# A change to a kernel

A Trainium2 kernel in raw Bass. Each change is traced through the code before it is run; then its result is given, and at the end why.

## The inputs

From the reference program:

~~~python
kernel_name = 'mk_conv_seq_d1_conv_nhwc512_08b3f2'
_drawn_inputs = setup_inputs
def setup_inputs(seed: int = 0):
    np.random.seed(seed)
    _w = jnp.asarray
    def _rec_inputs():
        import jax
        import jax.numpy as jnp
        _gk = jax.random.key(seed)
        x = 7.22e-05 + 1 * jax.random.normal(jax.random.fold_in(_gk, 1), (16, 32, 32, 512), jnp.float32)
        return x
    x = _rec_inputs()
    def _L0_conv_setup():
        import jax, jax.numpy as jnp
        import numpy as np
        CH = 512
        HEADS = 8
        HEAD_CH = 64
        HIDDEN = HEADS * HEAD_CH
        GROUPS = 32
        EPS = 1e-05
        def group_norm(x, scale, offset):
            b, h, w, c = x.shape
            xg = x.reshape(b, h, w, GROUPS, c // GROUPS)
            mean = jnp.mean(xg, axis=(1, 2, 4), keepdims=True)
            var = jnp.var(xg, axis=(1, 2, 4), keepdims=True)
            xg = (xg - mean) * jax.lax.rsqrt(var + EPS)
            return xg.reshape(b, h, w, c) * scale + offset
        key = jax.random.key(seed)
        ks = jax.random.split(key, 6)
        x = jax.random.normal(ks[0], (16, 32, 32, CH), dtype=jnp.float32)
        gn_scale = jnp.ones((CH,), dtype=jnp.float32)
        gn_offset = jnp.zeros((CH,), dtype=jnp.float32)
        w_qkv = jax.random.normal(ks[1], (CH, 3 * HIDDEN), dtype=jnp.float32) * 0.02
        w_out = jax.random.normal(ks[2], (HIDDEN, CH), dtype=jnp.float32) * 0.02
        b_out = jax.random.normal(ks[3], (CH,), dtype=jnp.float32) * 0.02
        return {'x': x, 'gn_scale': gn_scale, 'gn_offset': gn_offset, 'w_qkv': w_qkv, 'w_out': w_out, 'b_out': b_out}
    _L0_conv_all = _L0_conv_setup()
    _L0_conv_in = {k: v for k, v in _L0_conv_all.items() if k in ('gn_scale', 'gn_offset', 'w_qkv', 'w_out', 'b_out', )}
    del _L0_conv_all
    return {
        "x": x,
        "L0_conv_gn_scale": _L0_conv_in["gn_scale"],
        "L0_conv_gn_offset": _L0_conv_in["gn_offset"],
        "L0_conv_w_qkv": _L0_conv_in["w_qkv"],
        "L0_conv_w_out": _L0_conv_in["w_out"],
        "L0_conv_b_out": _L0_conv_in["b_out"],
    }
def setup_inputs(seed=0):
    import zlib
    import numpy as np
    out = dict(_drawn_inputs(seed))
    spreads = {'L0_conv_gn_scale': (1.0, 0.6), 'L0_conv_gn_offset': (0.0, 0.742)}
    factors = {'L0_conv_b_out': 3.014}
    for name, (base, spread) in spreads.items():
        noise = np.random.default_rng([zlib.crc32(name.encode()), seed]).standard_normal(out[name].shape)
        drawn = base * np.exp(spread * noise) if base else spread * noise
        out[name] = jnp.asarray(drawn.astype(out[name].dtype))
    for name, factor in factors.items():
        out[name] = (out[name] * factor).astype(out[name].dtype)
    return out
~~~

## The kernel

This version passes the check below. Parts that the changes do not touch are left out, as marked.

~~~python
import numpy as np
import concourse.bass as bass
from concourse import mybir
from contextlib import ExitStack
F32, F16, I32 = mybir.dt.float32, mybir.dt.float16, mybir.dt.int32
ACT = mybir.ActivationFunctionType
ALU = mybir.AluOpType
AX = mybir.AxisListType
P = 128
B, TOK, CH = 16, 1024, 512
HEADS, HD = 8, 64
GROUP = 16
EPS = 1e-5
CC = CH // P
TB = TOK // P
HALF = 512
VW = 130
LO = HD + 1
UNITS = 64
TOP = 2.0 ** 14
ROWC = 2.0 ** 15
SHIFT_UP = 8 * float(np.log(2.0))
EXPONENT = 0x7F800000
RSQRT_GUESS = float(0x5F3759DF)
NEWTON = 3
# ... lines 26 to 91 stand in the diff
def conv_attention(nc, x, gamma, beta, w_qkv, w_out, b_out, out):
    x_blocks = x.rearrange("b h w c -> (b h w) c").rearrange("(n p) c -> n p c", p=P)
    out_blocks = out.rearrange("b h w c -> (b h w) c").rearrange("(n p) c -> n p c", p=P)
    ctx = ExitStack()
    with ctx:
        def sb(name, shape, dt):
            return ctx.enter_context(nc.sbuf_tensor(name, shape, dt))
        def ps(name, shape, dt):
            return ctx.enter_context(nc.psum_tensor(name, shape, dt))
        def sem(name):
            return ctx.enter_context(nc.semaphore(name))
        ident32 = sb("ident32", [P, P], F32)
        ident16 = sb("ident16", [P, P], F16)
        group_mean = sb("group_mean", [P, P], F32)
# ... lines 106 to 108 left out
        wq = sb("wq", [P, 2, CC, 3 * CH], F16)
        wo = sb("wo", [P, 2, CC, CH], F16)
        red = sb("red", [P, 8], F32)
        top = sb("top", [P, 8], F32)
        pw = sb("pw", [P, 8], F32)
        sc = sb("sc", [P, 8], F32)
        inv = sb("inv", [P, 8], F32)
        tot = sb("tot", [P, 8], F32)
        cns = sb("cns", [P, 4], F32)
# ... lines 118 to 121 left out
        x_in = sb("x_in", [P, 2, CH], F32)
# ... lines 123 to 127 left out
        mv = sb("mv", [P, CC, 2], F32)
        gn = sb("gn", [P, 16, CC], F32)
        gmean, dev, dev2, vd, veps, half_v, three_halves, half_bits, root, a_c, ma_c, b_c, ah, bh, az, bz = (
            gn[:, i, :] for i in range(16))
        nt = sb("nt", [P, 2, CC], F32)
        xn = sb("xn", [P, 2, CC, TOK], F16)
        K1 = sb("K1", [P, 4, TOK], F16)
        K2 = sb("K2", [P, 4, TOK], F16)
        Q1 = sb("Q1", [P, 4, TOK], F16)
        Q2 = sb("Q2", [P, 4, TOK], F16)
        V = sb("V", [P, TB, 10, VW], F16)
        mx = sb("mx", [P, 2, TB, 2], F32)
        mx8 = sb("mx8", [P, TB], F32)
        ms = sb("ms", [P, 2, TB], F16)
# ... lines 142 to 147 left out
        O32 = sb("O32", [P, 2, TB, P], F32)
        OT = sb("OT", [P, 2, CC, TOK], F16)
        res = sb("res", [P, 4, CH], F32)
        w_stage = work[:, :].rearrange("p (c n) -> p c n", c=CC)
        wo_stage = P32[:, :, :].rearrange("p a b -> p (a b)").rearrange("p (c n) -> p c n", c=CC)
        w_abs = xn[:, :, :, :].rearrange("p a c n -> p (a c n)")[:, 0:CC * 3 * CH].rearrange(
# ... lines 154 to 160 stand in the diff
        const_ready = sem("const_ready")
        maxima_in = sem("maxima_in")
        maxima_out = sem("maxima_out")
        setup_step = sem("setup_step")
        bound_in = sem("bound_in")
        bound_out = sem("bound_out")
        setup_done = sem("setup_done")
        x_loaded = [sem(f"x_loaded{i}") for i in range(2)]
        res_loaded = [sem(f"res_loaded{i}") for i in range(4)]
        res_biased = sem("res_biased")
        stored = [sem(f"stored{i}") for i in range(4)]
# ... lines 172 to 177 stand in the diff
        dev_ready = sem("dev_ready")
        guess_ready = sem("guess_ready")
        newton_step = sem("newton_step")
        coef_ready = sem("coef_ready")
        silu_ready = sem("silu_ready")
        xn_f32 = sem("xn_f32")
        xn_hi = sem("xn_hi")
        xn_lo = sem("xn_lo")
        v_moved = sem("v_moved")
        mx8_ready = sem("mx8_ready")
        shift_ready = sem("shift_ready")
        scores_ready = sem("scores_ready")
        exp_done = sem("exp_done")
        lo_dve = sem("lo_dve")
        lo_pool = sem("lo_pool")
        pv_done = sem("pv_done")
        pv_lo_out = sem("pv_lo_out")
        pv_out = sem("pv_out")
        o_normed = sem("o_normed")
        block = ctx.enter_context(nc.Block())
        @block.sync
        def _(sp):
# ... lines 200 to 205 left out
            def load_x(image, t, filled):
                src = x_blocks[bass.ds(sp.snap(image * TB + t), 1)].rearrange("o p c -> p (o c)")
                wait(sp, side_filled, filled)
                sp.dma_start(x_in[:, t % 2, :], src).then_inc(x_loaded[t % 2], 16)
            def load_res(image, t):
                src = x_blocks[bass.ds(sp.snap(image * TB + t), 1)].rearrange("o p c -> p (o c)")
                wait(sp, stored[t % 4], 32 * image + 16 * (t // 4))
                sp.dma_start(res[:, t % 4, :], src).then_inc(res_loaded[t % 4], 16)
            def store(image, t, drained):
                dst = out_blocks[bass.ds(sp.snap(image * TB + t), 1)].rearrange("o p c -> p (o c)")
# ... lines 216 to 222 stand in the diff
                for u in range(16):
                    for use in side_uses(s, u, first, last):
# ... lines 225 to 240 stand in the diff
                for s in (1, 2, 3):
                    step(b, s, now)
                step(b + 1, 0, now)
            now = cnt.later(B - 1)
            for s in (1, 2, 3):
                step(B - 1, s, now, last=True)
# ... lines 247 to 253 stand in the diff
                sp.wait_ge(stored[t], 32 * B)
        @block.gpsimd
        def _(pool):
            nc.gpsimd.memset(ident32[:], 0.0).then_inc(const_ready, 1)
            nc.gpsimd.memset(group_mean[:], 1.0 / GROUP).then_inc(const_ready, 1)
# ... lines 259 to 286 left out
            def low_xn(image, c):
                pool.wait_ge(xn_hi, 4 * image + c + 1)
                nc.gpsimd.tensor_tensor(xn[:, 1, c, :], xT[:, c, :], xn[:, 0, c, :], ALU.subtract
                                        ).then_inc(xn_lo, 1)
            def add_bias(image, t):
                pool.wait_ge(res_loaded[t % 4], 32 * image + 16 * (t // 4) + 16)
                nc.gpsimd.tensor_tensor(res[:, t % 4, :], res[:, t % 4, :], bias[:], ALU.add
                                        ).then_inc(res_biased, 1)
            def low_probs(b, v):
                pool.wait_ge(exp_done, UNITS * b + v + 1)
                wait(pool, pv_done, UNITS * b + v - 3)
                nc.gpsimd.tensor_tensor(Pl[:, v % 4, :], P32[:, v % 2, :], Ph[:, v % 4, :], ALU.subtract
                                        ).then_inc(lo_pool, 1)
            def normalise(b, half):
                pool.wait_ge(pv_out, 16 * b + half + 1)
                pair, hh, q = half // 4 % 4, half // 2 % 2, half % 2
# ... lines 303 to 305 left out
            def step(b, s, first=False, last=False):
                for u in range(16):
                    v = 16 * s + u
                    if v % 2 == 0 and not (first and v == 0):
# ... lines 310 to 321 stand in the diff
            for c in range(CC):
                low_xn(0, c)
            step(0, 0, first=True)
            with pool.Fori(0, B - 1) as b:
# ... lines 326 to 331 left out
            normalise(B - 1, 15)
            for t in range(4, 8):
                add_bias(B - 1, t)
        @block.scalar
# ... lines 336 to 360 stand in the diff
                act.wait_ge(coef_ready, image + 1)
                wait(act, xn_f32, 4 * image + c)
                nc.scalar.activation(z, xT[:, c, :], ACT.Identity, scale=az[:, c:c + 1], bias=bz[:, c:c + 1])
                nc.scalar.activation(th, xT[:, c, :], ACT.Tanh, scale=ah[:, c:c + 1], bias=bh[:, c:c + 1]
                                     ).then_inc(silu_ready, 1)
            def exponentials(b, v):
                act.wait_ge(scores_ready, UNITS * b + v + 1)
                if v % 2 == 0:
                    wait(act, lo_dve, 32 * b + v // 2)
                else:
                    wait(act, lo_pool, 32 * b + v // 2)
                nc.scalar.activation(P32[:, v % 2, :], ST[:, v % 2, :], ACT.Exp, scale=cns[:, 0:1])
                wait(act, pv_done, UNITS * b + v - 3)
                nc.scalar.activation(Ph[:, v % 4, :], ST[:, v % 2, :], ACT.Exp, scale=cns[:, 0:1]
                                     ).then_inc(exp_done, 1)
            def low_sums(b, half):
                act.wait_ge(pv_done, UNITS * b + 4 * half + 4)
                wait(act, pv_out, 16 * b + half - 1)
                nc.scalar.activation(pv_lo[:, half % 2].rearrange("p (a q) d -> p a q d", a=2),
                                     pv_blocks[:, :, :, LO:LO + HD], ACT.Copy).then_inc(pv_lo_out, 1)
# ... lines 381 to 393 stand in the diff
                if use[0] == "var":
                    for c in range(CC):
                        silu_parts(0, c)
            step(0, 0, cnt, first=True)
            with act.Fori(0, B - 1) as b:
                now = cnt.later(b)
# ... lines 400 to 402 left out
            now = cnt.later(B - 1)
# ... lines 404 to 409 left out
        def _(dve):
# ... lines 411 to 436 left out
            nc.vector.tensor_reduce(red[:, 2:3], bound[:], AX.X, ALU.max).then_inc(maxima_in, 1)
# ... lines 438 to 447 left out
            nc.vector.tensor_scalar(bound16[:], bound[:], sc[:, 2:3], None, ALU.mult).then_inc(bound_in, 1)
# ... lines 449 to 451 left out
            scale_of(sc[:, 3:6], inv[:, 3:6], top[:, 3:6])
            then(nc.vector.tensor_scalar(tot[:, 0:3], inv[:, 3:6], inv[:, 0:1], inv[:, 2:3], ALU.mult, ALU.mult))
            then(nc.vector.tensor_scalar(cns[:, 0:1], tot[:, 0:1], tot[:, 1:2], HD ** -0.5, ALU.mult, ALU.mult))
            then(nc.vector.tensor_scalar(cns[:, 1:2], tot[:, 2:3], inv[:, 1:2], None, ALU.mult))
# ... lines 456 to 522 stand in the diff
                    dve.wait_ge(dve_step, n + 2)
# ... lines 524 to 532 stand in the diff
                    dve.wait_ge(dve_step, n + 1)
# ... lines 534 to 541 stand in the diff
                    stats.then_inc(bn_done, 1)
            def aggregate(image):
                for c in range(CC):
                    aggr = nc.vector.bn_aggr(mv[:, c, :], st[:, c, :])
                aggr.then_inc(chan_stats, 1)
                dve.wait_ge(chan_stats, image + 1)
            def coefficients(image):
                n = DVE_STEPS * image + 3
                dve.wait_ge(newton_step, 4 * NEWTON * (image + 1))
                nc.vector.tensor_tensor(a_c, gam[:], root, ALU.mult).then_inc(dve_step, 1)
                dve.wait_ge(dve_step, n + 1)
                nc.vector.tensor_tensor(ma_c, gmean, a_c, ALU.mult).then_inc(dve_step, 1)
                dve.wait_ge(dve_step, n + 2)
                nc.vector.tensor_tensor(b_c, bet[:], ma_c, ALU.subtract).then_inc(dve_step, 1)
                dve.wait_ge(dve_step, n + 3)
                nc.vector.tensor_scalar(ah, a_c, 0.5, None, ALU.mult)
                nc.vector.tensor_scalar(bh, b_c, 0.5, None, ALU.mult).then_inc(dve_step, 1)
# ... lines 559 to 561 left out
            def silu(image, c):
                dve.wait_ge(silu_ready, CC * image + c + 1)
                nc.vector.scalar_tensor_tensor(out=xT[:, c, :], in0=th, scalar=1.0, in1=z,
                                               op0=ALU.add, op1=ALU.mult).then_inc(xn_f32, 1)
                dve.wait_ge(xn_f32, CC * image + c + 1)
                nc.vector.tensor_copy(xn[:, 0, c, :], xT[:, c, :]).then_inc(xn_hi, 1)
            def low_probs(b, v):
                dve.wait_ge(exp_done, UNITS * b + v + 1)
                wait(dve, pv_done, UNITS * b + v - 3)
                nc.vector.tensor_tensor(Pl[:, v % 4, :], P32[:, v % 2, :], Ph[:, v % 4, :], ALU.subtract
                                        ).then_inc(lo_dve, 1)
            def sums(b, half):
                dve.wait_ge(pv_lo_out, 16 * b + half + 1)
                wait(dve, o_normed, 16 * b + half - 1)
                nc.vector.reciprocal(den[:, half % 2, :].rearrange("p (a q) -> p a q", a=2),
                                     pv_blocks[:, :, :, HD])
                nc.vector.tensor_tensor(pv_sum[:, half % 2].rearrange("p (a q) d -> p a q d", a=2),
                                        pv_blocks[:, :, :, 0:HD],
                                        pv_lo[:, half % 2].rearrange("p (a q) d -> p a q d", a=2), ALU.add
# ... lines 581 to 595 stand in the diff
                        move_v(b, cnt)
                    if s == 2 and not last:
# ... lines 598 to 612 stand in the diff
                    dve.wait_ge(bn_done, 1)
                    aggregate(0)
                if use[0] == "var":
# ... lines 616 to 621 stand in the diff
                for s in (1, 2, 3):
                    step(b, s, now)
                step(b + 1, 0, now)
            now = cnt.later(B - 1)
            for s in (1, 2, 3):
# ... lines 627 to 633 stand in the diff
            for i in range(3):
                for c in range(CC):
                    last_mm = nc.tensor.matmul(bound_psum[:, i, :], bound16[:, c:c + 1].to_broadcast([P, P]),
                                               w_abs[:, c, i * CH:(i + 1) * CH], start=(c == 0),
# ... lines 638 to 713 stand in the diff
                    pe.wait_ge(exp_done, UNITS * b + v + 1)
                    if v % 2 == 0:
                        pe.wait_ge(lo_dve, 32 * b + v // 2 + 1)
                    else:
                        pe.wait_ge(lo_pool, 32 * b + v // 2 + 1)
                    if kp == 0:
                        wait(pe, pv_out, 16 * b + v // 4)
                    if v == 0:
                        pe.wait_ge(side_drained, cnt.mark["v"])
                    if v == 48:
                        pe.wait_ge(v_moved, b + 1)
                kb = 2 * kp + i
                for qb in range(4):
                    at = i * HALF + qb * P
# ... lines 728 to 731 left out
                    ins = nc.tensor.matmul(pv_blocks[:, qb // 2, qb % 2, 0:LO], Pl[:, v % 4, at:at + P],
                                           V[:, kb, v_slot(head), 0:LO], start=False, stop=end,
                                           skip_group_check=True)
                if i == 1:
                    ins.then_inc(pv_done, 1)
# ... lines 737 to 758 stand in the diff
                for s in (1, 2, 3):
                    step(b, s, now)
                step(b + 1, 0, now)
            now = cnt.later(B - 1)
# ... lines 763 to 770 left out
def kernel(**inputs):
# ... lines 772 to 775 left out
    for name in _INS:
        a = np.ascontiguousarray(inputs[name])
        arrays[f"in_{name}"] = a
        args.append(nc.dram_tensor(f"in_{name}", a.shape, mybir.dt.from_np(a.dtype), kind="ExternalInput").ap())
    args.append(nc.dram_tensor("out_0", (B, 32, 32, CH), F32, kind="ExternalOutput").ap())
    conv_attention(nc, *args)
    return run(nc, [arrays], core_ids=[0]).results[0]["out_0"]
~~~

## The check

Each version is built for the chip and then run in the instruction-level simulator with its race detector on. The run must end, and the outputs must be finite and agree with the reference within bounds. A version can fail by a data race, a semaphore race, a deadlock, NaN or inf, wrong values, a read of memory that it has not written, or a refusal by the build. The simulator fills memory that was never written with NaN and refuses most reads of bytes that still belong to an earlier tile.

## Change 1, to the kernel above

~~~diff
--- before.py
+++ after.py
@@ -26,66 +26,74 @@
 NORMED_MAX = float(GROUP * TOK) ** 0.5
 Q_SCALE, K_SCALE, V_SCALE = 3, 4, 5
 DVE_STEPS = 7
-MAX_PER_W = [3, 3, 3, 3, 2, 2, 0, 0]
+MAX_PER_W = [3, 2, 3, 2, 3, 2, 1, 0]
 def head_slot(pair, hh):
     return (pair % 2) * 2 + hh
 def rows_of(hh):
     return slice(hh * HD, hh * HD + HD)
 def v_slot(head):
     return head + 2 if head < 6 else head - 6
-def side_uses(step, u, first=False, last=False):
-    uses = []
+def top_uses(step, u, last=False):
     w, hh = u % 8, u // 8
     nxt = (step, 1) if hh == 0 else ((step + 1) % 4, 0)
-    if not (last and step == 3 and hh == 1):
-        done = sum(MAX_PER_W[:w])
-        for i in range(done, done + MAX_PER_W[w]):
-            uses.append(("max", *nxt, i // 2, i % 2))
-        if w == 6:
-            uses += [("shift", *nxt, 0), ("shift", *nxt, 1)]
-    if hh == 0 and w % 2 == 0 and not (last and step == 3):
-        uses.append(("qk", (step + 1) % 4, "qk"[w // 2 % 2], w // 4))
-    if u == 3 and not (first and step == 0):
-        uses += [("ot", (step - 1) % 4, 0), ("ot", (step - 1) % 4, 1)]
+    if last and step == 3 and hh == 1:
+        return []
+    if w == 7:
+        return [("shift", *nxt, 0), ("shift", *nxt, 1)]
+    done = sum(MAX_PER_W[:w])
+    return [("max", *nxt, i // 2, i % 2) for i in range(done, done + MAX_PER_W[w])]
+def side_uses(step, u, first=False, last=False):
+    if u in (0, 2, 4, 6) and not (last and step == 3):
+        return [("qk", (step + 1) % 4, "qk"[u // 2 % 2], u // 4)]
+    if u in (3, 5) and not (first and step == 0):
+        return [("ot", (step - 1) % 4, u // 4)]
     if step == 0 and u >= 8 and not first:
-        uses.append(("out", u - 8))
+        return [("out", u - 8)]
     if step == 1 and u >= 8 and not last:
-        uses.append(("xt", u - 8))
-    if step == 2 and u in (5, 6) and not last:
-        uses.append(("mean",) if u == 5 else ("var",))
+        return [("xt", u - 8)]
+    if step == 2 and u in (7, 8) and not last:
+        return [("mean",) if u == 7 else ("var",)]
     if step == 3 and u >= 8 and not last:
-        uses.append(("v", u - 8))
-    return uses
+        return [("v", u - 8)]
+    return []
+def side_before(step, u, first=False, last=False):
+    if u > 0:
+        return side_uses(step, u - 1, first, last)
+    return side_uses(step - 1, 15, first, last) if step > 0 else [] if first else side_uses(3, 15)
 def image_of(use, b, step):
     if use[0] in ("xt", "mean", "var", "v") or (use[0] == "qk" and step == 3):
         return b + 1
     if use[0] == "out" or (use[0] == "ot" and step == 0):
         return b - 1
     return b
+def image_before(use, b, step, u):
+    return image_of(use, b, step) if u > 0 else image_of(use, b, step - 1) if step > 0 else b
 PROLOGUE = ([("xt", t) for t in range(TB)] + [("mean",), ("var",)]
-            + [("qk", 0, "qk"[i % 2], i // 2) for i in range(4)] + [("v", t) for t in range(TB)]
-            + [("max", 0, 0, i // 2, i % 2) for i in range(16)] + [("shift", 0, 0, 0), ("shift", 0, 0, 1)])
+            + [("qk", 0, "qk"[i % 2], i // 2) for i in range(4)] + [("v", t) for t in range(TB)])
+TOP_PROLOGUE = [("max", 0, 0, i // 2, i % 2) for i in range(16)] + [("shift", 0, 0, 0), ("shift", 0, 0, 1)]
 EPILOGUE = [("ot", 3, 0), ("ot", 3, 1)] + [("out", t) for t in range(TB)]
 IMAGE_USES = [x for s in range(4) for u in range(16) for x in side_uses(s, u)]
-WITH_HI = ("qk", "v", "ot")
+HI_PARTS = {"qk": 2, "v": 1, "ot": 1}
 class Count:
-    PER_IMAGE = {"use": len(IMAGE_USES), "hi": sum(x[0] in WITH_HI for x in IMAGE_USES)}
-    def __init__(self, use=0, hi=0, heads=0, marks=None, bank=0):
-        self.use, self.hi, self.heads, self.bank = use, hi, heads, bank
-        self.mark = dict(marks or {"qk": 0, "shift": 0, "v": 0, "ot": 0})
+    PER_IMAGE = {"side": len(IMAGE_USES), "hi": sum(HI_PARTS.get(x[0], 0) for x in IMAGE_USES),
+                 "top": HEADS * 18, "heads": HEADS}
+    def __init__(self, side=0, hi=0, top=0, heads=0, mark=None):
+        self.side, self.hi, self.top, self.heads = side, hi, top, heads
+        self.mark = dict(mark or {"qk": 0, "v": 0, "ot": 0})
     def passed(self, use):
-        self.use = self.use + 1
-        self.bank = 1 - self.bank
-        if use[0] in WITH_HI:
-            self.hi = self.hi + 1
+        if use[0] in ("max", "shift"):
+            self.top = self.top + 1
+            if use[0] == "shift" and use[3] == 1:
+                self.heads = self.heads + 1
+            return
+        self.side = self.side + 1
+        self.hi = self.hi + HI_PARTS.get(use[0], 0)
         if use[0] in self.mark:
-            self.mark[use[0]] = self.use
-        if use[0] == "shift" and use[3] == 1:
-            self.heads = self.heads + 1
+            self.mark[use[0]] = self.side
     def later(self, images):
-        n = images * self.PER_IMAGE["use"]
-        return Count(self.use + n, self.hi + images * self.PER_IMAGE["hi"], self.heads + images * HEADS,
-                     {kind: at + n for kind, at in self.mark.items()}, self.bank)
+        n = {name: images * per for name, per in self.PER_IMAGE.items()}
+        return Count(self.side + n["side"], self.hi + n["hi"], self.top + n["top"], self.heads + n["heads"],
+                     {kind: at + n["side"] for kind, at in self.mark.items()})
 def wait(eng, sem, count):
     if not isinstance(count, int) or count > 0:
         eng.wait_ge(sem, count)
@@ -154,7 +162,8 @@
             "p (c n) -> p c n", c=CC)
         ST = ps("ST", [P, 2, 2 * HALF], F32)
         PV = ps("PV", [P, 2, 512], F32)
-        SD = ps("SD", [P, 2, 512], F32)
+        SD = ps("SD", [P, 512], F32)
+        TP = ps("TP", [P, 512], F32)
         bound_psum = ST[:, :, :].rearrange("p a (b n) -> p (a b) n", n=512)
         pv_blocks = PV[:, :, 0:2 * (LO + HD)].rearrange("p a (q c) -> p a q c", q=2)
         w_loaded = sem("w_loaded")
@@ -172,6 +181,8 @@
         side_filled = sem("side_filled")
         side_hi = sem("side_hi")
         side_drained = sem("side_drained")
+        top_filled = sem("top_filled")
+        top_drained = sem("top_drained")
         bn_done = sem("bn_done")
         chan_stats = sem("chan_stats")
         dve_step = sem("dve_step")
@@ -216,7 +227,7 @@
                 wait(sp, side_drained, drained)
                 sp.dma_start(dst, res[:, t % 4, :]).then_inc(stored[t % 4], 16)
             def step(b, s, cnt, first=False, last=False):
-                filled = [cnt.use, cnt.use]
+                filled = [cnt.side, cnt.side]
                 if s == 1:
                     for t in range(4):
                         load_res(b, t)
@@ -225,16 +236,16 @@
                         cnt.passed(use)
                         if use[0] == "xt":
                             load_x(b + 1, use[1], filled[use[1]])
-                            filled.append(cnt.use)
+                            filled.append(cnt.side)
                         if use[0] == "out":
-                            store(b - 1, use[1], cnt.use)
+                            store(b - 1, use[1], cnt.side)
                             if use[1] < 4:
                                 load_res(b - 1, use[1] + 4)
             cnt = Count()
             for use in PROLOGUE:
                 cnt.passed(use)
                 if use[0] == "xt":
-                    load_x(0, use[1], cnt.use - 2)
+                    load_x(0, use[1], use[1] - 1)
             step(0, 0, cnt, first=True)
             with sp.Fori(0, B - 1) as b:
                 now = cnt.later(b)
@@ -247,7 +258,7 @@
             for use in EPILOGUE:
                 now.passed(use)
                 if use[0] == "out":
-                    store(B - 1, use[1], now.use)
+                    store(B - 1, use[1], now.side)
                     if use[1] < 4:
                         load_res(B - 1, use[1] + 4)
             for t in range(4):
@@ -310,12 +321,12 @@
                         low_probs(b, v - 1)
                     if v % 4 == 1 and not (first and v == 1):
                         normalise(b, v // 4 - 1)
-                    if s == 2 and u == 6 and not last:
+                    if s == 2 and u == 9 and not last:
                         newton(b + 1)
-                    if s == 2 and 9 <= u < 13 and not last:
-                        low_xn(b + 1, u - 9)
-                    if s == 2 and u >= 12:
-                        add_bias(b, u - 12)
+                    if s == 2 and u >= 12 and not last:
+                        low_xn(b + 1, u - 12)
+                    if s == 3 and u < 4:
+                        add_bias(b, u)
                     if s == 0 and 11 <= u < 15 and not first:
                         add_bias(b - 1, u - 7)
             newton(0)
@@ -336,25 +347,23 @@
         def _(act):
             act.wait_ge(setup_done, 1)
             def side(use, image, cnt):
-                bank = cnt.bank
-                if use[0] in WITH_HI:
-                    act.wait_ge(side_filled, cnt.use + 1)
+                if use[0] in HI_PARTS:
+                    act.wait_ge(side_filled, cnt.side + 1)
                 if use[0] == "qk":
                     _, pair, which, half = use
                     dst, col = (Q1, Q_SCALE) if which == "q" else (K1, K_SCALE)
                     for hh in range(2):
                         r = rows_of(hh)
-                        hi = nc.scalar.activation(dst[r, head_slot(pair, hh), bass.ts(half, HALF)],
-                                                  SD[r, bank, :], ACT.Identity, scale=sc[r, col:col + 1])
-                    hi.then_inc(side_hi, 1)
+                        nc.scalar.activation(dst[r, head_slot(pair, hh), bass.ts(half, HALF)], SD[r, :],
+                                             ACT.Identity, scale=sc[r, col:col + 1]).then_inc(side_hi, 1)
                 if use[0] == "v":
                     wait(act, v_moved, image)
                     nc.scalar.activation(V[:, use[1], 2:10, 0:HD],
-                                         SD[:, bank, :].rearrange("p (h d) -> p h d", d=HD), ACT.Identity,
+                                         SD[:].rearrange("p (h d) -> p h d", d=HD), ACT.Identity,
                                          scale=sc[:, V_SCALE:V_SCALE + 1]).then_inc(side_hi, 1)
                 if use[0] == "ot":
                     _, pair, half = use
-                    nc.scalar.activation(OT[:, 0, pair, bass.ts(half, HALF)], SD[:, bank, :], ACT.Copy
+                    nc.scalar.activation(OT[:, 0, pair, bass.ts(half, HALF)], SD[:], ACT.Copy
                                          ).then_inc(side_hi, 1)
                 cnt.passed(use)
             def silu_parts(image, c):
@@ -381,13 +390,13 @@
             def step(b, s, cnt, first=False, last=False):
                 for u in range(16):
                     v = 16 * s + u
+                    for use in side_before(s, u, first, last):
+                        side(use, image_before(use, b, s, u), cnt)
                     exponentials(b, v)
                     if v % 4 == 1 and not (first and v == 1):
                         low_sums(b, v // 4 - 1)
-                    for use in side_uses(s, u, first, last):
-                        side(use, image_of(use, b, s), cnt)
-                    if s == 2 and 8 <= u < 12 and not last:
-                        silu_parts(b + 1, u - 8)
+                    if s == 2 and 11 <= u < 15 and not last:
+                        silu_parts(b + 1, u - 11)
             cnt = Count()
             for use in PROLOGUE:
                 side(use, 0, cnt)
@@ -456,67 +465,55 @@
             then(nc.vector.reciprocal(cns[:, 2:3], cns[:, 0:1]))
             nc.vector.tensor_scalar(cns[:, 3:4], cns[:, 2:3], SHIFT_UP, None, ALU.mult).then_inc(setup_done, 1)
             dve.wait_ge(setup_done, 1)
-            def side(use, b, image, cnt):
-                kind, bank = use[0], cnt.bank
-                if kind == "shift" and use[3] == 0:
-                    dve.wait_ge(side_drained, cnt.use)
-                    nc.vector.tensor_reduce(mx8[:], mx[:, use[2]], AX.X, ALU.max).then_inc(mx8_ready, 1)
-                    dve.wait_ge(mx8_ready, cnt.heads + 1)
-                    nc.vector.tensor_scalar(ms[:, use[2], :], mx8[:], cns[:, 3:4], -1.0 / (HD * ROWC),
-                                            ALU.subtract, ALU.mult).then_inc(shift_ready, 1)
-                dve.wait_ge(side_filled, cnt.use + 1)
-                if kind in WITH_HI:
+            def side(use, image, cnt):
+                kind = use[0]
+                dve.wait_ge(side_filled, cnt.side + 1)
+                if kind in HI_PARTS:
                     dve.wait_ge(side_hi, cnt.hi + 1)
-                if kind == "max":
-                    _, pair, hh, qb, kh = use
-                    nc.vector.reduce_max(mx[:, hh, qb, kh:kh + 1], SD[:, bank, :], AX.X).then_inc(side_drained, 1)
-                if kind == "shift":
-                    _, pair, hh, half = use
-                    r = rows_of(1 - hh)
-                    nc.vector.tensor_copy(Q2[r, head_slot(pair, hh), bass.ts(half, HALF)], SD[r, bank, :]
-                                          ).then_inc(side_drained, 1)
                 if kind == "qk":
                     _, pair, which, half = use
                     cols = bass.ts(half, HALF)
                     for hh in range(2):
                         r, other, slot = rows_of(hh), rows_of(1 - hh), head_slot(pair, hh)
+                        hi, lo, col = ((Q1[r, slot, cols], Q2[r, slot, cols], Q_SCALE) if which == "q" else
+                                       (K1[r, slot, cols], K1[other, slot, cols], K_SCALE))
+                        if hh == 1:
+                            dve.wait_ge(side_hi, cnt.hi + 2)
+                        low = nc.vector.scalar_tensor_tensor(out=lo, in0=SD[r, :], scalar=sc[r, col:col + 1],
+                                                             in1=hi, op0=ALU.mult, op1=ALU.subtract)
+                    low.then_inc(side_drained, 1)
+                    for hh in range(2):
+                        r, other, slot = rows_of(hh), rows_of(1 - hh), head_slot(pair, hh)
                         if which == "q":
                             nc.vector.tensor_copy(Q1[other, slot, cols], Q1[r, slot, cols])
-                            low = nc.vector.scalar_tensor_tensor(
-                                out=Q2[r, slot, cols], in0=SD[r, bank, :], scalar=sc[r, Q_SCALE:Q_SCALE + 1],
-                                in1=Q1[r, slot, cols], op0=ALU.mult, op1=ALU.subtract)
                         else:
                             nc.vector.tensor_copy(K2[r, slot, cols], K1[r, slot, cols])
-                            low = nc.vector.scalar_tensor_tensor(
-                                out=K1[other, slot, cols], in0=SD[r, bank, :], scalar=sc[r, K_SCALE:K_SCALE + 1],
-                                in1=K1[r, slot, cols], op0=ALU.mult, op1=ALU.subtract)
-                    low.then_inc(side_drained, 1)
                 if kind == "v":
                     wait(dve, v_moved, image)
                     nc.vector.scalar_tensor_tensor(
-                        out=V[:, use[1], 2:10, LO:LO + HD], in0=SD[:, bank, :].rearrange("p (h d) -> p h d", d=HD),
+                        out=V[:, use[1], 2:10, LO:LO + HD], in0=SD[:].rearrange("p (h d) -> p h d", d=HD),
                         scalar=sc[:, V_SCALE:V_SCALE + 1], in1=V[:, use[1], 2:10, 0:HD],
                         op0=ALU.mult, op1=ALU.subtract).then_inc(side_drained, 1)
                 if kind == "ot":
                     _, pair, half = use
                     cols = bass.ts(half, HALF)
-                    nc.vector.tensor_tensor(OT[:, 1, pair, cols], SD[:, bank, :], OT[:, 0, pair, cols],
+                    nc.vector.tensor_tensor(OT[:, 1, pair, cols], SD[:], OT[:, 0, pair, cols],
                                             ALU.subtract).then_inc(side_drained, 1)
                 if kind == "out":
                     dve.wait_ge(res_biased, TB * image + use[1] + 1)
-                    nc.vector.scalar_tensor_tensor(out=res[:, use[1] % 4, :], in0=SD[:, bank, :],
+                    nc.vector.scalar_tensor_tensor(out=res[:, use[1] % 4, :], in0=SD[:],
                                                    scalar=cns[:, 1:2], in1=res[:, use[1] % 4, :],
                                                    op0=ALU.mult, op1=ALU.add).then_inc(side_drained, 1)
                 if kind == "xt":
                     wait(dve, xn_lo, CC * image)
                     wait(dve, xn_hi, CC * image)
                     nc.vector.tensor_copy(xT[:, :, bass.ts(use[1], P)],
-                                          SD[:, bank, :].rearrange("p (c n) -> p c n", c=CC)
+                                          SD[:].rearrange("p (c n) -> p c n", c=CC)
                                           ).then_inc(side_drained, 1)
                 if kind == "mean":
                     n = DVE_STEPS * image
-                    nc.vector.tensor_copy(gmean, SD[:, bank, 0:CC]).then_inc(side_drained, 1)
-                    dve.wait_ge(side_drained, cnt.use + 1)
+                    nc.vector.tensor_copy(gmean, SD[:, 0:CC]).then_inc(side_drained, 1)
+                    dve.wait_ge(side_drained, cnt.side + 1)
                     nc.vector.tensor_tensor(dev, mv[:, :, 0], gmean, ALU.subtract).then_inc(dve_step, 1)
                     dve.wait_ge(dve_step, n + 1)
                     nc.vector.tensor_tensor(dev2, dev, dev, ALU.mult).then_inc(dve_step, 1)
@@ -524,9 +521,9 @@
                     nc.vector.tensor_tensor(vd, dev2, mv[:, :, 1], ALU.add).then_inc(dev_ready, 1)
                 if kind == "var":
                     n = DVE_STEPS * image + 2
-                    nc.vector.tensor_scalar(veps, SD[:, bank, 0:CC], EPS, None, ALU.add
+                    nc.vector.tensor_scalar(veps, SD[:, 0:CC], EPS, None, ALU.add
                                             ).then_inc(side_drained, 1)
-                    dve.wait_ge(side_drained, cnt.use + 1)
+                    dve.wait_ge(side_drained, cnt.side + 1)
                     nc.vector.tensor_scalar(half_v, veps, 0.5, None, ALU.mult)
                     nc.vector.tensor_scalar(half_bits.bitcast(I32), veps.bitcast(I32), 1, None,
                                             ALU.logical_shift_right).then_inc(dve_step, 1)
@@ -534,8 +531,27 @@
                     nc.vector.tensor_scalar(root.bitcast(I32), half_bits.bitcast(I32), -1.0, RSQRT_GUESS,
                                             ALU.mult, ALU.add).then_inc(guess_ready, 1)
                 cnt.passed(use)
+            def shifts(hh, cnt):
+                dve.wait_ge(top_drained, cnt.top)
+                nc.vector.tensor_reduce(mx8[:], mx[:, hh], AX.X, ALU.max).then_inc(mx8_ready, 1)
+                dve.wait_ge(mx8_ready, cnt.heads + 1)
+                nc.vector.tensor_scalar(ms[:, hh, :], mx8[:], cns[:, 3:4], -1.0 / (HD * ROWC),
+                                        ALU.subtract, ALU.mult).then_inc(shift_ready, 1)
+            def top_use(use, cnt):
+                dve.wait_ge(top_filled, cnt.top + 1)
+                if use[0] == "max":
+                    _, pair, hh, qb, kh = use
+                    nc.vector.reduce_max(mx[:, hh, qb, kh:kh + 1], TP[:], AX.X).then_inc(top_drained, 1)
+                else:
+                    _, pair, hh, half = use
+                    r = rows_of(1 - hh)
+                    nc.vector.tensor_copy(Q2[r, head_slot(pair, hh), bass.ts(half, HALF)], TP[r, :]
+                                          ).then_inc(top_drained, 1)
+                cnt.passed(use)
+                if use[0] == "max" and use[3:] == (TB - 1, 1):
+                    shifts(use[2], cnt)
             def channel_stats(image, i, cnt):
-                dve.wait_ge(side_drained, cnt.use)
+                dve.wait_ge(side_drained, cnt.side)
                 c, half = i // 2, i % 2
                 stats = nc.vector.bn_stats(st[:, c, 6 * half:6 * half + 6], xT[:, c, bass.ts(half, HALF)])
                 if i == 7:
@@ -581,15 +597,20 @@
                                         ).then_inc(pv_out, 1)
             def move_v(b, cnt):
                 wait(dve, pv_done, UNITS * b)
-                dve.wait_ge(side_drained, cnt.use)
+                dve.wait_ge(side_drained, cnt.side)
                 nc.vector.tensor_copy(V[:, :, 0:2, :], V[:, :, 8:10, :]).then_inc(v_moved, 1)
             def step(b, s, cnt, first=False, last=False):
                 for u in range(16):
                     v = 16 * s + u
+                    for use in side_before(s, u, first, last):
+                        side(use, image_before(use, b, s, u), cnt)
+                    tops = top_uses(s, u, last)
+                    for use in tops[0:1]:
+                        top_use(use, cnt)
                     if v % 2 == 1:
                         low_probs(b, v - 1)
-                    for use in side_uses(s, u, first, last):
-                        side(use, b, image_of(use, b, s), cnt)
+                    for use in tops[1:]:
+                        top_use(use, cnt)
                     if v % 4 == 1 and not (first and v == 1):
                         sums(b, v // 4 - 1)
                     if s == 0 and u == 7:
@@ -598,15 +619,15 @@
                         if u < 4:
                             channel_stats(b + 1, 2 * u, cnt)
                             channel_stats(b + 1, 2 * u + 1, cnt)
-                        if u == 4:
+                        if u == 5:
                             aggregate(b + 1)
-                        if u == 7:
+                        if u == 10:
                             coefficients(b + 1)
-                        if 9 <= u < 13:
-                            silu(b + 1, u - 9)
+                        if u >= 12:
+                            silu(b + 1, u - 12)
             cnt = Count()
             for use in PROLOGUE:
-                side(use, 0, 0, cnt)
+                side(use, 0, cnt)
                 if use == ("xt", TB - 1):
                     for i in range(8):
                         channel_stats(0, i, cnt)
@@ -616,6 +637,8 @@
                     coefficients(0)
                     for c in range(CC):
                         silu(0, c)
+            for use in TOP_PROLOGUE:
+                top_use(use, cnt)
             step(0, 0, cnt, first=True)
             with dve.Fori(0, B - 1) as b:
                 now = cnt.later(b)
@@ -627,7 +650,7 @@
                 step(B - 1, s, now, last=True)
             sums(B - 1, 15)
             for use in EPILOGUE:
-                side(use, B - 1, B - 1, now)
+                side(use, B - 1, now)
         @block.tensor
         def _(pe):
             pe.wait_ge(bound_in, 1)
@@ -638,76 +661,86 @@
                                                stop=(c == CC - 1))
             last_mm.then_inc(bound_out, 1)
             pe.wait_ge(setup_done, 1)
-            def three_passes(bank, stationary, moving):
-                for c in range(CC):
-                    for i, j in ((0, 0), (0, 1), (1, 0)):
-                        ins = nc.tensor.matmul(SD[:, bank, :], stationary(i, c), moving(j, c),
-                                               start=(c == 0 and i + j == 0), stop=(c == CC - 1 and i == 1))
+            SPLIT = ("qk", "v", "out")
+            PASSES = [(c, i, j) for c in range(CC) for i, j in ((0, 0), (0, 1), (1, 0))]
+            def three_passes(stationary, moving, part):
+                for c, i, j in PASSES if part is None else PASSES[:6] if part == 0 else PASSES[6:]:
+                    ins = nc.tensor.matmul(SD[:], stationary(i, c), moving(j, c),
+                                           start=(c == 0 and i + j == 0), stop=(c == CC - 1 and i == 1))
                 return ins
-            def side(use, image, cnt):
-                kind, bank = use[0], cnt.bank
-                wait(pe, side_drained, cnt.use - 1)
-                if kind == "max":
+            def top_use(use, cnt):
+                wait(pe, top_drained, cnt.top)
+                if use[0] == "max":
                     _, pair, hh, qb, kh = use
                     r, slot = rows_of(hh), head_slot(pair, hh)
                     if qb == kh == 0:
                         wait(pe, side_drained, cnt.mark["qk"])
-                    ins = nc.tensor.matmul(SD[:, bank, :], Q1[r, slot, bass.ts(qb, P)],
-                                           K1[r, slot, bass.ts(kh, HALF)], start=True, stop=True)
-                if kind == "shift":
+                    ins = nc.tensor.matmul(TP[:], Q1[r, slot, bass.ts(qb, P)], K1[r, slot, bass.ts(kh, HALF)],
+                                           start=True, stop=True)
+                else:
                     _, pair, hh, half = use
                     pe.wait_ge(shift_ready, cnt.heads + 1)
                     for i in range(4):
                         qb = 4 * half + i
-                        ins = nc.tensor.matmul(SD[:, bank, bass.ts(i, P)],
-                                               ms[:, hh, qb:qb + 1].to_broadcast([P, P]), ident16[:],
-                                               start=True, stop=True)
+                        ins = nc.tensor.matmul(TP[:, bass.ts(i, P)], ms[:, hh, qb:qb + 1].to_broadcast([P, P]),
+                                               ident16[:], start=True, stop=True)
+                ins.then_inc(top_filled, 1)
+                cnt.passed(use)
+            def side(use, image, cnt, part=None):
+                kind = use[0]
+                if part != 1:
+                    wait(pe, side_drained, cnt.side)
                 if kind == "qk":
                     _, pair, which, half = use
                     col = pair * P + (0 if which == "q" else CH)
-                    pe.wait_ge(xn_lo, CC * (image + 1))
-                    ins = three_passes(bank, lambda i, c: wq[:, i, c, col:col + P],
-                                       lambda j, c: xn[:, j, c, bass.ts(half, HALF)])
+                    if part != 1:
+                        pe.wait_ge(xn_lo, CC * (image + 1))
+                    ins = three_passes(lambda i, c: wq[:, i, c, col:col + P],
+                                       lambda j, c: xn[:, j, c, bass.ts(half, HALF)], part)
                 if kind == "v":
-                    ins = three_passes(bank, lambda i, c: xn[:, i, c, bass.ts(use[1], P)],
-                                       lambda j, c: wq[:, j, c, 2 * CH:3 * CH])
+                    ins = three_passes(lambda i, c: xn[:, i, c, bass.ts(use[1], P)],
+                                       lambda j, c: wq[:, j, c, 2 * CH:3 * CH], part)
+                if kind == "out":
+                    if part != 1:
+                        pe.wait_ge(side_drained, cnt.mark["ot"])
+                    ins = three_passes(lambda i, c: OT[:, i, c, bass.ts(use[1], P)],
+                                       lambda j, c: wo[:, j, c, :], part)
+                if part == 0:
+                    return
                 if kind == "ot":
                     _, pair, half = use
                     pe.wait_ge(o_normed, 16 * image + 4 * (pair + 1))
                     for i in range(4):
-                        ins = nc.tensor.transpose(SD[:, bank, bass.ts(i, P)], O32[:, pair % 2, 4 * half + i, :],
+                        ins = nc.tensor.transpose(SD[:, bass.ts(i, P)], O32[:, pair % 2, 4 * half + i, :],
                                                   ident32[:])
-                if kind == "out":
-                    pe.wait_ge(side_drained, cnt.mark["ot"])
-                    ins = three_passes(bank, lambda i, c: OT[:, i, c, bass.ts(use[1], P)],
-                                       lambda j, c: wo[:, j, c, :])
                 if kind == "xt":
                     t = use[1]
                     pe.wait_ge(x_loaded[t % 2], 16 * (TB // 2 * image + t // 2 + 1))
                     for c in range(CC):
-                        ins = nc.tensor.transpose(SD[:, bank, bass.ts(c, P)], x_in[:, t % 2, bass.ts(c, P)],
+                        ins = nc.tensor.transpose(SD[:, bass.ts(c, P)], x_in[:, t % 2, bass.ts(c, P)],
                                                   ident32[:])
                 if kind == "mean":
                     pe.wait_ge(chan_stats, image + 1)
-                    ins = nc.tensor.matmul(SD[:, bank, 0:CC], group_mean[:], mv[:, :, 0], start=True, stop=True)
+                    ins = nc.tensor.matmul(SD[:, 0:CC], group_mean[:], mv[:, :, 0], start=True, stop=True)
                 if kind == "var":
                     pe.wait_ge(dev_ready, image + 1)
-                    ins = nc.tensor.matmul(SD[:, bank, 0:CC], group_mean[:], vd, start=True, stop=True)
+                    ins = nc.tensor.matmul(SD[:, 0:CC], group_mean[:], vd, start=True, stop=True)
                 ins.then_inc(side_filled, 1)
                 cnt.passed(use)
-            def scores(b, v, cnt):
+            def scores(b, v, i, cnt):
                 head, q, kp = v // 8, v // 4 % 2, v % 4
                 slot = head_slot(head // 2, head % 2)
-                if v % 8 == 0:
-                    pe.wait_ge(side_drained, cnt.mark["shift"])
-                wait(pe, exp_done, UNITS * b + v - 1)
-                for i in range(2):
-                    kb = bass.ts(2 * kp + i, P)
-                    dst = ST[:, v % 2, bass.ts(i, HALF)]
-                    nc.tensor.matmul(dst, K1[:, slot, kb], Q1[:, slot, bass.ts(q, HALF)], start=True, stop=False)
-                    ins = nc.tensor.matmul(dst, K2[:, slot, kb], Q2[:, slot, bass.ts(q, HALF)], start=False,
-                                           stop=True)
-                ins.then_inc(scores_ready, 1)
+                if i == 0:
+                    if v % 8 == 0:
+                        pe.wait_ge(top_drained, cnt.top)
+                    wait(pe, exp_done, UNITS * b + v - 1)
+                kb = bass.ts(2 * kp + i, P)
+                dst = ST[:, v % 2, bass.ts(i, HALF)]
+                nc.tensor.matmul(dst, K1[:, slot, kb], Q1[:, slot, bass.ts(q, HALF)], start=True, stop=False)
+                ins = nc.tensor.matmul(dst, K2[:, slot, kb], Q2[:, slot, bass.ts(q, HALF)], start=False,
+                                       stop=True)
+                if i == 1:
+                    ins.then_inc(scores_ready, 1)
             def times_v(b, v, i, cnt):
                 head, kp = v // 8, v % 4
                 if i == 0:
@@ -737,22 +770,29 @@
             def step(b, s, cnt, first=False, last=False):
                 for u in range(16):
                     v = 16 * s + u
-                    uses = side_uses(s, u, first, last)
-                    scores(b, v, cnt)
-                    for use in uses[0:1]:
-                        side(use, image_of(use, b, s), cnt)
+                    sides, tops = side_uses(s, u, first, last), top_uses(s, u, last)
+                    before = (b, v - 2) if v >= 2 else (b - 1, UNITS + v - 2)
+                    scores(b, v, 0, cnt)
+                    scores(b, v, 1, cnt)
+                    for use in tops[0:1]:
+                        top_use(use, cnt)
                     if not (first and v < 2):
-                        before = (b, v - 2) if v >= 2 else (b - 1, UNITS + v - 2)
                         times_v(*before, 0, cnt)
-                    for use in uses[1:2]:
-                        side(use, image_of(use, b, s), cnt)
-                    if not (first and v < 2):
                         times_v(*before, 1, cnt)
-                    for use in uses[2:]:
-                        side(use, image_of(use, b, s), cnt)
+                    for use in sides:
+                        if use[0] in SPLIT:
+                            side(use, image_of(use, b, s), cnt, part=0)
+                    for use in tops[1:2]:
+                        top_use(use, cnt)
+                    for use in sides:
+                        side(use, image_of(use, b, s), cnt, part=1 if use[0] in SPLIT else None)
+                    for use in tops[2:]:
+                        top_use(use, cnt)
             cnt = Count()
             for use in PROLOGUE:
                 side(use, 0, cnt)
+            for use in TOP_PROLOGUE:
+                top_use(use, cnt)
             step(0, 0, cnt, first=True)
             with pe.Fori(0, B - 1) as b:
                 now = cnt.later(b)
~~~

### Trace

1. The diff in order.
- `MAX_PER_W` becomes `[3,2,3,2,3,2,1,0]`. The max and shift uses move into `top_uses`, and `side_uses` returns at most one use per unit.
- `side_before` and `image_before` are new: a one-unit delay for consumers.
- `Count` gains `side` and `top` and loses `bank`.
- PSUM: `SD` shrinks to one bank and `TP` takes one bank. New semaphores are `top_filled` and `top_drained`.
- SP: counts are renamed, and the prologue waits `use[1] - 1`.
- Pool: `newton` moves to u 9, `low_xn` to u 12-15, `add_bias` to step 3.
- ACT: `side_hi` is incremented per half of a qk. Sides run from `side_before`, and `silu_parts` is at u 11-14.
- DVE: the qk low parts come before the copies; there are new `shifts` and `top_use`; sides run from `side_before`; aggregate, coefficients and silu move.
- PE: `top_use` is new, and split passes run with `part`. `side` waits for `side_drained >= cnt.side`.

2. Max and shift counts. 3+2+3+2+3+2+1 = 16 maxima fall in w 0-6, and the two shifts are at w = 7. `HEADS * 18` = 144 per image matches. `shifts` runs after `use[3:] == (7, 1)`, which is the sixteenth max, with `wait_ge(top_drained, cnt.top)`. PE's shift waits for `shift_ready >= cnt.heads + 1`. This closes.

3. PSUM space: ST takes 4 banks, PV 2, SD 1 and TP 1, which is 8 of 8.

4. qk halves. ACT now increments after rows 0-63, so DVE may read SD rows 0-63 while ACT reads rows 64-127 of the same bank. Is that a bank collision? The Trainium skill's PSUM page says different 32-partition quadrants of one bank may be accessed together, and these are quadrants 0-1 against 2-3. DVE's second half waits for `cnt.hi + 2`. `HI_PARTS["qk"]` = 2 keeps the count. This closes.

5. The copies into `Q1[other]` and `K2[r]` now follow the `side_drained` increment. Does anyone read them too early? The max reads only `Q1[r]` and `K1[r]`, which ACT wrote before the low part. The scores wait for `top_drained >= cnt.top`, incremented by later DVE instructions on a strict FIFO queue. No fault is seen here when the producers are in step.

6. Are the delayed consumers in step with PE? Prologue: PE, ACT and DVE each pass 8 + 2 + 4 + 8 = 22 sides. In `step(0, 0, first=True)` PE's `side_uses` gives qk at u 0, 2, 4, 6, with no ot and no out, so PE reaches 26. The consumers run `side_before(0, 0, first=True)` = `[]`, then u-1 for u = 1..15, giving the same four qk. They also reach 26, and nothing is outstanding from u = 15.

7. Loop trip b = 0, `step(b, 1, now)` at u = 0. `side_before(1, 0, False, False)` evaluates `side_uses(step - 1, 15, first, last)` = `side_uses(0, 15)`. Step 0, u >= 8 and not first returns `[("out", 7)]`. PE issued no such use, since its step 0 had `first=True`. The loop body is traced once for all b, so it cannot drop this for b = 0. For b >= 1 a real out(7) exists from `step(b + 1, 0)` of the trip before. The one on trip 0 is a phantom.

8. What the phantom does on DVE. `image_before` gives `image_of(use, b, 0)` = b - 1 = -1. `dve.wait_ge(side_filled, cnt.side + 1)` waits for 27. PE supplies 27 at step 1, u = 0 with `("qk", 2, "q", 0)`, after `side_drained >= 26`. "out" is not in `HI_PARTS`. Then `res_biased >= TB * image + use[1] + 1` = -8 + 7 + 1 = 0, which is no wait at all. DVE runs `scalar_tensor_tensor(out=res[:, 3, :], in0=SD[:], ..., in1=res[:, 3, :])`.

9. Who writes `res[:, 3, :]`? SP at s == 1 runs `load_res(b, 3)`: `wait(stored[3], 0)`, then a DMA with `then_inc(res_loaded[3], 16)`. The printed waiter on `res_loaded` is Pool's `add_bias`, now at step 3, u 3. DVE has waited on neither `res_loaded[3]` nor a nonzero `res_biased`. The DMA write and DVE's read and write of `res[:, 3, :]` are therefore unordered. In time the DMA has probably landed, because SP runs ahead, but no semaphore says so. Could an indirect chain order them? Pool has not reached `add_bias(0, 3)`, and the fill of 27 comes from PE, which waits on no res semaphore. This is a data race on `res`.

10. Further effects. ACT's phantom only does `cnt.passed`, so its q use waits for fill 28. DVE's phantom raised `side_drained` to 27, so PE at u = 2 overwrites SD with the k product and fills 28. ACT then takes k values as q. At step 1, u = 8, PE's max waits for `mark["qk"]`. The mark is met one drain early.

11. Does the run end? PE's var at step 2, u = 8 waits for `dev_ready >= 2`. DVE increments that only inside mean, and its mean index is one too high, so it waits for the fill that var would make. PE and DVE then wait on each other: a certain deadlock at step 2 of trip 0, if the run gets there.

12. Remaining places. The stale `mark["qk"]` on entering the body is at most the total issued so far, which is harmless. `x_in` in the prologue: `use[1] - 1` equals the old `cnt.use - 2`, since `cnt.use` was t + 1. `silu_parts` for c at u = 11 + c and `silu` at u = 12 + c agree across engines. The last step's `side_before(1, 0, last=True)` gives the real out(7).

13. Weighing. Three faults share one cause, the phantom `("out", 7)` on the first loop trip. The unordered access to `res[:, 3, :]` at step 1, u = 0 holds on every schedule and comes first. The mixed operands follow, then the step 2 deadlock. The race detector should report the data race before the hang; the main doubt is whether the hang is reported instead.

Verdict before the run: it fails with a data race (chance of passing: 2 in 100).

### Result

The version deadlocked.

~~~text
DeadlockException: Deadlock detected!
simulate(): machine quiescent with 22 timeline(s) still parked — deadlock:
  core 0 I-387: parked on SemWait { wait: SyncWait { sync_type: semaphore, id: 144, ant_name: Some("pv_out"), wait_mode: sem_ge_reg, wait_value: None, wait_reg: Some("Pool_tmp_384") }, receive_overhead_ns: 35 }
  core 0 I-5160: parked on SemWait { wait: SyncWait { sync_type: semaphore, id: 123, ant_name: Some("top_drained"), wait_mode: sem_ge_reg, wait_value: None, wait_reg: Some("PE_tmp_5157") }, receive_overhead_ns: 29 }
  core 0 I-9856: parked on SemWait { wait: SyncWait { sync_type: semaphore, id: 119, ant_name: Some("side_filled"), wait_mode: sem_ge_reg, wait_value: None, wait_reg: Some("SP_tmp_132") }, receive_overhead_ns: 0 }
[cut]
~~~

## Trying a fix

Step 7 found it: the phantom `("out", 7)` leaves ACT and DVE one side ahead. At step 1, u = 1, DVE awaits `side_filled` 28; PE, parked on `top_drained`, cannot fill it, and Pool awaits `pv_out`. The list is cut. Consumers must finish step 0's last side inside step 0.

~~~diff
--- before.py
+++ after.py
@@ -60,5 +60,7 @@
     if u > 0:
         return side_uses(step, u - 1, first, last)
-    return side_uses(step - 1, 15, first, last) if step > 0 else [] if first else side_uses(3, 15)
+    if step == 1 or first:
+        return []
+    return side_uses(step - 1, 15, first, last) if step > 0 else side_uses(3, 15)
 def image_of(use, b, step):
     if use[0] in ("xt", "mean", "var", "v") or (use[0] == "qk" and step == 3):
@@ -398,4 +400,7 @@
                     if s == 2 and 11 <= u < 15 and not last:
                         silu_parts(b + 1, u - 11)
+                if s == 0:
+                    for use in side_uses(s, 15, first, last):
+                        side(use, image_of(use, b, s), cnt)
             cnt = Count()
             for use in PROLOGUE:
@@ -626,4 +631,7 @@
                         if u >= 12:
                             silu(b + 1, u - 12)
+                if s == 0:
+                    for use in side_uses(s, 15, first, last):
+                        side(use, image_of(use, b, s), cnt)
             cnt = Count()
             for use in PROLOGUE:
~~~

All engines now enter the body with 26 sides passed, and each trip adds one full image. PE fills out(7) at step 0, u = 15, after both shifts, and DVE takes it after draining those shifts, so no cycle appears. `res_biased` is complete by Pool's u = 14. The remaining risk is an ordering fault later in the body, which the early deadlock hid, possibly resting on left-out lines; the recount of the silu, statistics and bias moves shows none. Chance of passing: 84 in 100.

The patched version passed the check.

The pass confirms that the consumers' list at the loop boundary was the fault; the patched version was not run on a chip. The patch cures it. The first cause misplaces the stop: not "At step 1, u = 1", "`side_filled` 28", but u = 0 and fill 27, before DVE is ahead. "Consumers must finish" is too strong: a peeled step 1 could serve too.

## Why change 1 failed

After `step(0, 0, first=True)` PE and DVE both stand at side count 26, 22 prologue uses plus four qk. DVE starts unit 16 with the phantom and waits for `side_filled >= 27`, ahead of `tops[0:1]`. PE fills `tops[0]`, which is number 55 after 18 + 36, and computes qk `part=0`. At `tops[1:2]`, `wait(pe, top_drained, cnt.top)` needs 55, and DVE has drained 54. Fill 27 comes only from `part=1`, after that wait, so PE and DVE wait on each other.

The code's own rule decides: consumers must consume exactly the fills that PE issues, in order. Before the change ACT and DVE took `side_uses(s, u, first, last)` in PE's own unit, so the peeled step could not set the lists apart. The patch takes out(7) in PE's own step again. These are plain semaphore waits in a cycle, so a chip would hang too.

The trace in hindsight. Step 8 went wrong: "PE supplies 27 at step 1, u = 0". It checked only PE's `side_drained` wait. In PE's unit `for use in tops[1:2]` stands between `part=0` and `part=1`, while DVE's unit puts the `side_before` uses ahead of `tops[0:1]`. Listing both engines' unit 16 in order closes the cycle at once.

DVE therefore never runs the phantom `scalar_tensor_tensor`. Step 9's race on `res`, step 10's mixed operands, and step 11's later deadlock were not reached, and step 13's "holds on every schedule" is false.

Step 7 found the phantom, but treats it as a fault of trip 0 only. With N side uses per trip, a real out(7) is fill 26 + N while the consumers would await 27 + N, so every trip is misaligned. Step 12 makes the same slip: at `step(B - 1, 1, now, last=True)` the name is the real out(7), but its fill is number 26 + (B - 1)N, already counted, and the consumers would await one more. The patched version has no phantom and so none of these later faults.

To carry over. When consumers are delayed by one unit across a peeled first step and a loop, compare the producer's and consumers' use lists at the loop boundary. On a mismatch, write out both engines' waits for that unit in order before assuming that the awaited fill arrives.
